# A change to a kernel

A Trainium2 kernel in raw Bass. Each change is traced through the code before it is run; then its result is given, and at the end why.

## The inputs

From the reference program:

~~~python
kernel_name = 'mk_flamingo_gated_d1_seqx_r4_95a286'
~~~

The reference program's inputs, by name, type and shape:

~~~text
x: float32 [8, 512, 256]
ctx_1024: float32 [8, 512, 256]
g_xattn: float32 [1]
g_ffn: float32 [1]
L0_xattn_Wq: float32 [256, 256]
L0_xattn_bq: float32 [256]
L0_xattn_Wk: float32 [256, 256]
L0_xattn_bk: float32 [256]
L0_xattn_Wv: float32 [256, 256]
L0_xattn_bv: float32 [256]
L0_xattn_Wo: float32 [256, 256]
L0_xattn_bo: float32 [256]
L0_ffn_clip_x: float32 [1]
L0_ffn_clip_down: float32 [1]
L0_ffn_w_gate: float32 [704, 256]
L0_ffn_w_up: float32 [704, 256]
L0_ffn_w_down: float32 [256, 704]
~~~

## The kernel

This version passes the check below. Parts that the changes do not touch are left out, as marked.

~~~python
from contextlib import ExitStack
import numpy as np
import concourse.bass as bass
from concourse import mybir
F32 = mybir.dt.float32
BF16 = mybir.dt.bfloat16
I16 = mybir.dt.int16
ALU = mybir.AluOpType
ACT = mybir.ActivationFunctionType
AX = mybir.AxisListType
B, S, D = 8, 512, 256
H, HD = 16, 16
INNER = 704
P = 128
NT = B * S // P
TPB = S // P
KC = D // P
# ... lines 18 to 26 left out
EPS = 1e-5
QMAX = 127.0
MAGIC = 12582912.0
SCALE = HD ** -0.5
NI = INNER // P
REST = INNER - NI * P
NIC = NI + 1
NROW = 2 * NIC + KC * NIC * P // D
PAIRS = NT // 8
SLOTS = 2 * NI + 1
DMA = 16
def over_batches(eng, body, count, peel_last, peel_first=1):
    for b in range(peel_first):
        body(b)
    with eng.Fori(peel_first, count - 1 if peel_last else count) as b:
        body(b)
    if peel_last:
        body(count - 1)
def wait_if(eng, sem, value):
    if not isinstance(value, int) or value > 0:
        eng.wait_ge(sem, value)
def is_first(b):
    return isinstance(b, int) and b == 0
def beyond_second(b):
    return not isinstance(b, int) or b >= 2
def is_last(b):
    return isinstance(b, int) and b == B - 1
def build(nc, a, scratch, out_dram):
    top = ExitStack()
    with top:
        def sb(stack, name, shape, dt=F32):
            return stack.enter_context(nc.sbuf_tensor(name, shape, dt))
        def ps(stack, name, shape, dt=F32):
            return stack.enter_context(nc.psum_tensor(name, shape, dt))
        def sem(name):
            return top.enter_context(nc.semaphore(name))
        X = sb(top, "X", [P, NT, D])
# ... lines 64 to 71 stand in the diff
        onesf = sb(top, "onesf", [P, P])
        gates = sb(top, "gates", [P, 4])
        tanhg = sb(top, "tanhg", [P, 2])
        clipe = sb(top, "clipe", [P, 2])
        clips = sb(top, "clips", [P, 2])
        bo_b = sb(top, "bo_b", [P, D])
        wf = sb(top, "wf", [P, NROW, D])
        wfq = sb(top, "wfq", [P, NROW, D], BF16)
        wd = wf[:, 2 * NIC:NROW, :].rearrange("p r n -> p (r n)").rearrange("p (c n) -> p c n", c=KC)
        wdq = wfq[:, 2 * NIC:NROW, :].rearrange("p r n -> p (r n)").rearrange("p (c n) -> p c n", c=KC)
        wmax = sb(top, "wmax", [P, NROW])
        wscale = sb(top, "wscale", [P, NROW])
        winv = sb(top, "winv", [P, NROW])
        WD = NROW - KC
        wgT = sb(top, "wgT", [P, KC, NIC * P], BF16)
        wuT = sb(top, "wuT", [P, KC, NIC * P], BF16)
# ... lines 88 to 106 stand in the diff
                      [(mean[:, cols], tmp[0][:], half, ALU.mult),
                       (tmp[3][:], tmp[1][:], quarter, ALU.mult),
                       (tmp[4][:], tmp[2][:], per, ALU.mult)],
# ... lines 110 to 126 stand in the diff
        wo_raw = sb(mid, "wo_raw", [P, KC, D])
        bv_col = sb(mid, "bv_col", [P, KC])
        bv_rep = sb(mid, "bv_rep", [P, KC, P])
        bo_raw = sb(mid, "bo_raw", [P, D])
        q6 = [sb(mid, f"q6_{g}", [ROWS + MROWS, HPU, S], BF16) for g in range(UPB)]
        k6 = [sb(mid, f"k6_{g}", [ROWS + MROWS, HPU, S], BF16) for g in range(UPB)]
        parts = sb(mid, "parts", [P, 4, 3, S], BF16)
        unit_in = [sem(f"unit_in{g}") for g in range(UPB)]
        NLOAD = 2 * NTERM * DMA
        def load_unit(sp, b, g, which=(0, 1)):
            both = ((k6[g], TERMS_K, 2), (q6[g], TERMS_Q, 0))
            for dst, terms, c0 in (both[w] for w in which):
                for t, n in enumerate(terms):
                    src = scratch[n, c0 + g // 2, (g % 2) * 64:(g % 2) * 64 + 64, bass.ds(b * S, S)]
                    sp.dma_start(dst[t * HD:(t + 1) * HD, :, :], src.rearrange("(h d) t -> d h t", d=HD)).then_inc(unit_in[g], DMA)
        work = sb(mid, "work", [P, 4, 2, S])
        bias = sb(mid, "bias", [P, 4])
        cs = sb(mid, "cs", [P, 2, S])
        stA = ExitStack()
# ... lines 146 to 154 stand in the diff
        v_ps = ps(psA, "v_ps", [P, TPB, D])
        k_ps = ps(psA, "k_ps", [P, 2, S])
        bias_in = sem("bias_in")
        x0_in = sem("x0_in")
# ... lines 159 to 162 left out
        gate_in = sem("gate_in")
        late_in = sem("late_in")
        const_ready = sem("const_ready")
        tanh_ready = sem("tanh_ready")
# ... lines 167 to 172 stand in the diff
        xnT_ready = sem("xnT_ready")
        v_ready = sem("v_ready")
        v_kept = sem("v_kept")
        qk_ready = sem("qk_ready")
# ... lines 177 to 183 stand in the diff
        stored = [sem(f"stored{i}") for i in range(4)]
        NSTORE = 3 * DMA
        def rope(dve, b, i):
# ... lines 187 to 192 stand in the diff
            o = i + 1 - 2 * h
            nc.vector.scalar_tensor_tensor(work[:, i, 1, :], src[:, 1 - h, :], bias[:, o:o + 1], cs[:, 1, :], ALU.add, ALU.mult).then_inc(rot_ready, 1)
        def rope_sum(eng, ns, b, i):
# ... lines 196 to 220 stand in the diff
        CONSTS = 5
        with nc.Block() as block:
            @block.sync
            def _(sp):
                ctx_v = a["ctxT"].rearrange("(c p) t -> p c t", p=P)
                x_v = a["x"].rearrange("(t p) d -> p t d", p=P)
# ... lines 227 to 252 stand in the diff
                sp.dma_start(wv[:], a["wvT"].rearrange("(c p) n -> p c n", p=P)).then_inc(v_in, DMA)
# ... lines 254 to 263 stand in the diff
                        sp.dma_start(wf[lo:lo + REST, row + NI, :], a[name][NI * P:INNER, :]).then_inc(late_in, DMA)
                wd_v = a["w_down"].rearrange("(c p) n -> p c n", p=P)
                sp.dma_start(wd[:, :, 0:INNER], wd_v).then_inc(late_in, DMA)
                sp.dma_start(wd[:, :, INNER:NIC * P], wd_v[:, :, NI * P:INNER]).then_inc(late_in, DMA)
# ... lines 268 to 291 stand in the diff
                    pe.wait_ge(xn_ready, TPB * (b + 1))
                    for c in range(KC):
                        if not is_first(b):
                            pe.wait_ge(xnT_ready, KC * (b - 1) + c + 1)
                        for t in range(TPB):
                            last = nc.tensor.transpose(xT_ps[:, c, t * P:(t + 1) * P], xn[:, t, c * P:(c + 1) * P], ident[:])
                        last.then_inc(xT_ready, 1)
                    if is_first(b):
                        pe.wait_ge(v_in, DMA)
                    for j in range(2):
                        if not is_first(b):
# ... lines 303 to 309 stand in the diff
                    else:
                        pe.wait_ge(rot_ready, 4 * (b - 1) + 4)
                    for m in range(2):
                        for c in range(KC):
                            if m == 0:
# ... lines 315 to 321 stand in the diff
                    act.wait_ge(shift_ready, b + 1)
                    wait_if(act, xT_ready, KC * b)
# ... lines 324 to 330 stand in the diff
                            mid_part(act, b - 1, i)
                        for i in (2, 3):
                            hi_part(act, b - 1, i)
                    for c in range(KC):
                        act.wait_ge(xT_ready, KC * b + c + 1)
                        if c == 0:
                            wait_if(act, qk_ready, 2 * b)
                        nc.scalar.activation(xnT[:, c, :], xT_ps[:, c, :], ACT.Copy).then_inc(xnT_ready, 1)
                    if not is_first(b):
                        for i in (2, 3):
                            mid_part(act, b - 1, i)
                    for j in range(2):
                        act.wait_ge(v_ready, 2 * b + j + 1)
                        nc.scalar.activation(V[:, bass.ds(TPB * b + 2 * j, 2), :], v_ps[:, 2 * j:2 * j + 2, :], ACT.Copy).then_inc(v_kept, 1)
                    for i in (0, 1):
                        hi_part(act, b, i)
                    if not is_last(b):
                        normalise(b + 1)
                normalise(0)
                over_batches(act, body, B, True, 2)
                act.wait_ge(gate_in, DMA)
                nc.scalar.activation(tanhg[:], gates[:, 0:2], ACT.Tanh).then_inc(tanh_ready, 1)
                nc.scalar.activation(clipe[:], gates[:, 2:4], ACT.Exp, scale=-1.0).then_inc(tanh_ready, 1)
            @block.vector
# ... lines 355 to 362 stand in the diff
                        for i in (2, 3):
# ... lines 364 to 407 stand in the diff
                    nc.gpsimd.memset(ln_const[:, i, :], value).then_inc(ln_const_ready, 1)
                for m, value in ((ident, 0.0), (identb, 0.0), (onesf, 1.0)):
                    nc.gpsimd.memset(m[:], value).then_inc(const_ready, 1)
                pool.wait_ge(const_ready, 3)
# ... lines 412 to 424 stand in the diff
        prob = [sb(stB, f"prob{i}", [P, HPU, S]) for i in range(2)]
        v_u = [sb(stB, f"v_u{i}", [P, TPB, HPU, 32]) for i in range(2)]
        negm = [sb(stB, f"negm{i}", [P, HPU * TPB]) for i in range(2)]
        msplit = [sb(stB, f"msplit{i}", [P, 2, HPU * TPB], BF16) for i in range(2)]
        mrow = [sb(stB, f"mrow{i}", [2 * HPU * TPB, P], BF16) for i in range(2)]
        oT = sb(stB, "oT", [P, S])
        recip = sb(stB, "recip", [P, TPB, HPU])
        attn = sb(stB, "attn", [P, TPB, D])
        attnT = sb(stB, "attnT", [P, 2, 2, KC, P])
        diag = sb(stB, "diag", [P, KC, P])
# ... lines 435 to 463 left out
        w_int = sem("w_int")
        wT_ready = sem("wT_ready")
        wT_kept = sem("wT_kept")
        diag_ready = sem("diag_ready")
# ... lines 468 to 470 left out
        woT_ready = sem("woT_ready")
# ... lines 472 to 476 left out
        def wait_bank_read(eng, read, u, i):
            n = 16 * u + i
            back = {0: 4, 1: 2, 2: 4, 15: 2}.get(i, 3)
            if not isinstance(n, int) or n >= back:
                eng.wait_ge(read, n - back + 1)
# ... lines 482 to 486 left out
        with nc.Block() as block:
            @block.sync
            def _(sp):
                def max_rows(n, g):
                    sp.wait_ge(mrow_ready, n + 1)
                    for i in range(MROWS):
                        sp.dma_start(q6[g][ROWS + i:ROWS + i + 1, :, :].rearrange("o h (t p) -> o (h t) p", p=P),
                                     mrow[g % 2][i * HPU * TPB:(i + 1) * HPU * TPB, :]).then_inc(mrow_in[g], DMA)
                def body(b):
                    for g in range(UPB):
                        u = UPB * b + g
                        nb, ng = (b + 1, g - 1) if g else (b, 3)
                        if not (is_last(b) and g):
                            if not (is_first(b) and g == 0):
                                sp.wait_ge(st_ready, 16 * u)
                            load_unit(sp, nb, ng)
                        if not (is_last(b) and g == 3):
                            max_rows(u + 1, (g + 1) % UPB)
# ... lines 505 to 508 left out
                for i in range(4):
                    sp.wait_ge(stored[i], B * NSTORE)
                over_batches(sp, body, B, True)
            @block.tensor
            def _(pe):
# ... lines 514 to 551 left out
                def weight_transpose(n):
                    pe.wait_ge(w_int, 1)
# ... lines 554 to 558 left out
                def down_scales():
                    pe.wait_ge(diag_ready, KC)
# ... lines 561 to 578 left out
                def attn_transpose(b, hf):
# ... lines 580 to 588 left out
                    for t in range(2):
                        for c in range(KC):
                            at = (2 * t + c) * P
                            last = nc.tensor.transpose(dst[:, at:at + P], attn[:, 2 * hf + t, c * P:(c + 1) * P], ident[:])
                    last.then_inc(atT_ready, 1)
                def project(b, hf):
# ... lines 595 to 603 left out
                    pe.wait_ge(woT_ready, 1)
# ... lines 605 to 609 left out
                def body(b):
                    for g in range(UPB):
                        u = UPB * b + g
                        mb, mg = (b, g + 2) if g < 2 else (b + 1, g - 2)
                        ahead = not (is_last(b) and g >= 2)
# ... lines 615 to 661 left out
            def _(act):
                def exps(b, g, kt, hs):
                    s = TPB * (UPB * b + g) + kt
                    for h in hs:
# ... lines 666 to 668 left out
                        nc.scalar.activation(prob[kt % 2][:, h, :], st_ps[bank(HPU * kt + h)][:], ACT.Exp, scale=SCALE).then_inc(exp_done, 1)
                def take_max(b, g):
                    act.wait_ge(maxT_ready, UPB * b + g + 2)
                    nc.scalar.activation(mrow[(g + 1) % 2][:], misc_ps[0:2 * HPU * TPB, 0:P // 2].bitcast(BF16), ACT.Copy).then_inc(mrow_ready, 1)
                def take_out(b, g):
# ... lines 674 to 677 left out
                    nc.scalar.activation(oT[:], pv_ps[:], ACT.Copy).then_inc(oT_ready, 1)
                def take_attn(b, hf):
                    act.wait_ge(atT_ready, 2 * (b - 1) + hf + 1)
                    src = mx_ps[0] if is_tail(b) and hf else misc_ps
                    nc.scalar.activation(attnT[:, hf].rearrange("p t c q -> p (t c q)"), src[:], ACT.Copy).then_inc(attnT_ready, 1)
                def body(b):
                    for g in range(UPB):
                        for kt in range(TPB):
                            if kt == 1 and not (is_first(b) and g == 0):
                                take_out(b, g)
                            exps(b, g, kt, (0, 1))
                            if kt == 1 and not (is_last(b) and g == 3):
                                take_max(b, g)
                            if kt >= 2 and g == 1 and not is_first(b):
                                take_attn(b, kt - 2)
                            exps(b, g, kt, (2, 3))
# ... lines 694 to 706 left out
            def _(dve):
                def maxima(b, g, h, qts):
                    for qt in qts:
                        n = 16 * (UPB * b + g) + 4 * h + qt
                        dve.wait_ge(mx_ready, n + 1)
                        nc.vector.tensor_reduce(negm[g % 2][:, h * TPB + qt:h * TPB + qt + 1], mx_ps[bank(TPB * h + qt)][:], op=ALU.max,
                                                axis=AX.X, negate=True).then_inc(mx_read, 1)
# ... lines 714 to 723 left out
                def residual(b, hf):
# ... lines 725 to 728 left out
                    nc.vector.tensor_tensor(xt, src.rearrange("p (t d) -> p t d", t=2), xt, ALU.add).then_inc(x1_ready, 1)
                def x1_statistics(b, hf):
                    dve.wait_ge(x1_ready, 2 * (b - 1) + hf + 1)
                    for t in range(2):
                        T = TPB * (b - 1) + 2 * hf + t
                        nc.vector.bn_stats(stats[:, bass.ds(T, 1), :].rearrange("p o s -> p (o s)"),
                                           X[:, bass.ds(T, 1), :].rearrange("p o d -> p (o d)")).then_inc(stats_ready[1], 1)
                def x1_normalise(b):
                    dve.wait_ge(ln_ready[1], b + 1)
                    for t in range(TPB):
                        T = TPB * b + t
                        nc.vector.tensor_scalar(V[:, bass.ds(T, 1), :].rearrange("p o d -> p (o d)"), X[:, bass.ds(T, 1), :].rearrange("p o d -> p (o d)"),
                                                mean[:, bass.ds(T, 1)], rstd[:, bass.ds(T, 1)], ALU.subtract, ALU.mult).then_inc(xn_done, 1)
# ... lines 742 to 744 left out
                def body(b):
                    for g in range(UPB):
                        mb, mg = (b, g + 2) if g < 2 else (b + 1, g - 2)
                        ahead = not (is_last(b) and g >= 2)
                        for kt in range(TPB):
                            if ahead:
                                maxima(mb, mg, kt, (0, 1))
                            if kt == 0 and not (is_first(b) and g < 2):
                                normalise(b, g)
                            if kt == 2 and g >= 2 and not is_first(b):
                                residual(b, g - 2)
                            if ahead:
                                maxima(mb, mg, kt, (2, 3))
                            if kt == 3 and g >= 2 and not is_first(b):
                                x1_statistics(b, g - 2)
                            if g == 1 and kt == 2 and beyond_second(b):
                                x1_largest(b - 2)
                            if is_first(b):
                                weight_maxima(TPB * g + kt)
                            if is_last(b) and g >= 2 and 4 * (g - 2) + kt < NWT:
                                keep_weights(4 * (g - 2) + kt)
                            if is_last(b) and g == 3 and kt == 1:
                                dve.wait_ge(ds_ready, 1)
                                nc.vector.tensor_scalar(dscale[:], mx_ps[1][:, 0:D], tanhg[:, 1:2], None, ALU.mult).then_inc(ds_read, 1)
                pieces = [(wgT[:].rearrange("p c (i q) -> p (c i) q", q=P), 0, 12), (wuT[:].rearrange("p c (i q) -> p (c i) q", q=P), 12, 24),
                          (wdT[:].rearrange("p i (c q) -> p (i c) q", q=P), 24, 36)]
                def weight_maxima(n):
                    if n == 0:
                        dve.wait_ge(late_in, 11 * DMA)
                    if n < 12:
                        nc.vector.tensor_reduce(wmax[:, n:n + 1], wf[:, n, :], op=ALU.max, axis=AX.X, apply_absolute_value=True).then_inc(w_step, 1)
                    elif n < 12 + KC:
                        i = n - 12
                        nc.vector.tensor_reduce(wmax[:, WD + i:WD + i + 1], wd[:, i, 0:INNER], op=ALU.max, axis=AX.X,
                                                apply_absolute_value=True).then_inc(w_step, 1)
                    elif n == 14:
                        dve.wait_ge(w_step, 2 * NIC + KC)
                        for lo, hi in ((0, 2 * NIC), (WD, NROW)):
                            last = nc.vector.tensor_scalar(wscale[:, lo:hi], wmax[:, lo:hi], 1.0 / QMAX, None, ALU.mult)
                        last.then_inc(w_step, 1)
                        dve.wait_ge(tanh_ready, 2)
                        nc.vector.tensor_scalar(clips[:], clipe[:], 1.0, QMAX, ALU.add, ALU.mult).then_inc(clip_step, 1)
                    else:
                        dve.wait_ge(w_step, 2 * NIC + KC + 1)
                        for lo, hi in ((0, 2 * NIC), (WD, NROW)):
                            last = nc.vector.reciprocal(winv[:, lo:hi], wscale[:, lo:hi])
                        last.then_inc(w_step, 1)
                        dve.wait_ge(clip_step, 1)
                        nc.vector.reciprocal(clips[:], clips[:])
                def keep_weights(n):
                    dve.wait_ge(wT_ready, n + 1)
                    for dst, lo, hi in pieces:
                        s0, s1 = max(lo, 8 * n), min(hi, 8 * n + 8)
# ... lines 798 to 812 stand in the diff
                    maxima(0, 1, h, range(TPB))
                dve.wait_ge(bo_ready, 1)
                nc.vector.tensor_scalar(bo_b[:], bo_b[:], tanhg[:, 0:1], None, ALU.mult).then_inc(bo_ready, 1)
                body(0)
                body(1)
                with dve.Fori(2, B - 1) as b:
# ... lines 819 to 827 left out
                ln_moments(nc.vector, dve, 1, B - 1)
                x1_normalise(B - 1)
                x1_largest(B - 1)
            @block.gpsimd
            def _(pool):
# ... lines 833 to 840 stand in the diff
                pool.wait_ge(v_blank, 2)
                for i in range(2):
                    nc.gpsimd.memset(v_u[i][:, :, :, HD:HD + 1], 1.0).then_inc(v_blank, 1)
                def split_max(b, g):
                    u = UPB * b + g
                    pool.wait_ge(mx_read, 16 * u + 16)
                    if not (is_first(b) and g < 2):
                        pool.wait_ge(maxT_ready, u - 1)
                    nc.gpsimd.tensor_tensor(msplit[g % 2][:, 0, :], negm[g % 2][:], onesf[:, 0:HPU * TPB], ALU.mult).then_inc(msplit_step, 1)
                    pool.wait_ge(msplit_step, u + 1)
                    nc.gpsimd.tensor_tensor(msplit[g % 2][:, 1, :], negm[g % 2][:], msplit[g % 2][:, 0, :], ALU.subtract).then_inc(msplit_ready, 1)
                def unit_values(b, g):
                    u = UPB * b + g
                    if not (is_first(b) and g < 2):
# ... lines 855 to 866 stand in the diff
                            x1_normalise(b - 2)
                        if g == 2:
                            for t in range(TPB):
                                xt = X[:, bass.ds(TPB * b + t, 1), :].rearrange("p o d -> p (o d)")
                                last = nc.gpsimd.tensor_tensor(xt, xt, bo_b[:], ALU.add)
                            last.then_inc(xb_ready, 1)
                def x1_normalise(b):
                    pool.wait_ge(ln_ready[1], b + 1)
                    tiles = bass.ds(TPB * b, TPB)
                    m, s = (v[:, tiles].unsqueeze(2).broadcast_to([P, TPB, D]) for v in (mean, rstd))
                    nc.gpsimd.tensor_tensor(V[:, tiles, :], X[:, tiles, :], m, ALU.subtract).then_inc(xn_step, 1)
                    pool.wait_ge(xn_step, b + 1)
                    nc.gpsimd.tensor_tensor(V[:, tiles, :], V[:, tiles, :], s, ALU.mult).then_inc(xn_done, TPB)
                pool.wait_ge(v_blank, 4)
                unit_values(0, 0)
# ... lines 882 to 898 stand in the diff
                body(B - 1)
                ln_moments(nc.gpsimd, pool, 1, B - 2)
                for b in (B - 2, B - 1):
                    ln_power(pool, 1, b)
# ... lines 903 to 968 left out
        def wait_product(eng, p, s):
            if s in BY_POOL:
                eng.wait_ge(hg_ready, NPOOL * p + BY_POOL.index(s) + 1)
            else:
                eng.wait_ge(hv_ready, NDVE * p + sum(t not in BY_POOL for t in range(s + 1)))
# ... lines 974 to 986 left out
        with nc.Block() as block:
            @block.tensor
            def _(pe):
                def spread(n):
                    pe.wait_ge(amax_ready, n + 1)
                    nc.tensor.transpose(spread_ps, amax[:, n:n + 1].broadcast_to([P, P]), ident[:]).then_inc(spread_ready, 1)
# ... lines 993 to 1055 left out
            def _(act):
                def body(p):
                    for s, (ck, c) in enumerate(SLOT):
                        act.wait_ge(gu_ready, SLOTS * p + s + 1)
                        up, us = ring_user(p, s, UR)
                        if not no_slot(up):
                            wait_product(act, up, us)
                        nc.scalar.activation(sil[s % UR], g_ps[s % GR], ACT.Silu, scale=gscale[:, c:c + 1]).then_inc(sil_ready, 1)
                        if s in BY_POOL:
                            j = BY_POOL.index(s)
                            bp, bj = ring_user(p, j, UBR, NPOOL)
                            if not no_slot(bp):
                                act.wait_ge(hg_ready, NPOOL * bp + bj + 1)
                            nc.scalar.activation(upb[j % UBR], u_ps[s % UR], ACT.Copy, scale=gscale[:, NIC + c:NIC + c + 1]).then_inc(upb_ready, 1)
                        if s == 7 and not last_pair(p):
                            keep_chunk(p + 1)
                def keep_chunk(p):
                    act.wait_ge(xqT_ready, 2 * p + 1)
                    nc.scalar.activation(xqT[0], xqT_ps, ACT.Copy).then_inc(xqT_kept[0], 1)
# ... lines 1075 to 1115 left out
                def body(p):
                    for s, (ck, c) in enumerate(SLOT):
                        if s not in BY_POOL:
                            n = SLOTS * p + s
                            dve.wait_ge(sil_ready, n + 1)
                            nc.vector.scalar_tensor_tensor(hst[:, bass.ds(n, 1), :].rearrange("p o t -> p (o t)"), u_ps[s % UR],
                                                           gscale[:, NIC + c:NIC + c + 1], sil[s % UR], ALU.mult, ALU.mult).then_inc(hv_ready, 1)
                        if s in LARGEST:
                            back, j = LARGEST[s]
                            if not no_slot(p - back):
                                largest(p - back, j)
                        if s == 2:
                            keep_chunk(p)
                        if not last_pair(p):
                            if s == 3:
                                clip_x(p + 1, 0)
                            if s == 7:
                                clip_x(p + 1, 1)
# ... lines 1134 to 1231 left out
~~~

## The check

Each version is built for the chip and then run in the instruction-level simulator with its race detector on. The run must end, and the outputs must be finite and agree with the reference within bounds. A version can fail by a data race, a semaphore race, a deadlock, NaN or inf, wrong values, a read of memory that it has not written, or a refusal by the build. The simulator fills memory that was never written with NaN and refuses most reads of bytes that still belong to an earlier tile.

## Change 1, to the kernel above

~~~diff
--- before.py
+++ after.py
@@ -64,8 +64,6 @@
         V = sb(top, "V", [P, NT, D])
         stats = sb(top, "stats", [P, NT, 6])
         mean = sb(top, "mean", [P, NT])
-        negmean = sb(top, "negmean", [P, NT])
-        shift = sb(top, "shift", [P, NT])
         rstd = sb(top, "rstd", [P, NT])
         ident = sb(top, "ident", [P, P])
         identb = sb(top, "identb", [P, P], BF16)
@@ -88,19 +86,19 @@
         wdT = sb(top, "wdT", [P, NIC, D], BF16)
         xmax = sb(top, "xmax", [P, B])
         dscale = sb(top, "dscale", [P, D])
-        LN_CONST = (0.5, 0.25, 1.0 / D, EPS, -0.5)
+        LN_CONST = (0.5, 0.25, 1.0 / D, EPS, -0.5, -1.0)
         ln_const = sb(top, "ln_const", [P, len(LN_CONST), TPB])
         ln_tmp = [[sb(top, f"ln_tmp{k}_{i}", [P, TPB]) for i in range(8)] for k in range(2)]
         ln_const_ready = sem("ln_const_ready")
         stats_ready = [sem("x_stats"), sem("x1_stats")]
         ln_step = [sem("ln_step_x"), sem("ln_step_x1")]
         ln_ready = [sem("ln_ready_x"), sem("ln_ready_x1")]
-        LN_STEPS = [10, 9]
+        LN_STEPS = 9
         def ln_moments(ns, eng, k, b):
             eng.wait_ge(stats_ready[k], TPB * (b + 1))
             tmp, step = ln_tmp[k], ln_step[k]
             cols = bass.ds(TPB * b, TPB)
-            half, quarter, per, eps, neg_half = (ln_const[:, i, :] for i in range(len(LN_CONST)))
+            half, quarter, per, eps = (ln_const[:, i, :] for i in range(4))
             levels = [[(tmp[0][:], stats[:, cols, 1], stats[:, cols, 4], ALU.add),
                        (tmp[1][:], stats[:, cols, 1], stats[:, cols, 4], ALU.subtract),
                        (tmp[2][:], stats[:, cols, 2], stats[:, cols, 5], ALU.add)],
@@ -110,17 +108,15 @@
                       [(tmp[5][:], tmp[3][:], tmp[1][:], ALU.mult),
                        (tmp[6][:], tmp[4][:], eps, ALU.add)],
                       [(tmp[7][:], tmp[5][:], tmp[6][:], ALU.add)]]
-            if k == 0:
-                levels[1].append((negmean[:, cols], tmp[0][:], neg_half, ALU.mult))
             done = 0
             for level in levels:
                 if done:
-                    eng.wait_ge(step, LN_STEPS[k] * b + done)
+                    eng.wait_ge(step, LN_STEPS * b + done)
                 for out, x0, x1, op in level:
                     ns.tensor_tensor(out, x0, x1, op).then_inc(step, 1)
                 done += len(level)
         def ln_power(eng, k, b):
-            eng.wait_ge(ln_step[k], LN_STEPS[k] * (b + 1))
+            eng.wait_ge(ln_step[k], LN_STEPS * (b + 1))
             nc.gpsimd.tensor_tensor(rstd[:, bass.ds(TPB * b, TPB)], ln_tmp[k][7][:], ln_const[:, 4, :], ALU.pow).then_inc(ln_ready[k], 1)
         mid = ExitStack()
         woT = sb(mid, "woT", [P, KC, D])
@@ -146,9 +142,15 @@
         wq = sb(stA, "wq", [P, KC, D])
         wk = sb(stA, "wk", [P, KC, D])
         wv = sb(stA, "wv", [P, KC, D])
-        ctx = sb(stA, "ctx", [P, KC, S])
+        ctx = [sb(stA, f"ctx{i}", [P, KC, S]) for i in range(2)]
         xn = sb(stA, "xn", [P, TPB, D])
         xnT = sb(stA, "xnT", [P, KC, S])
+        x_stats = sb(stA, "x_stats", [P, TPB, 6])
+        moments = sb(stA, "moments", [P, TPB, 2])
+        x_spread = sb(stA, "x_spread", [P, TPB])
+        x_rstd = sb(stA, "x_rstd", [P, TPB])
+        negmean = sb(stA, "negmean", [P, TPB])
+        shift = sb(stA, "shift", [P, TPB])
         psA = ExitStack()
         xT_ps = ps(psA, "xT_ps", [P, KC, S])
         q_ps = ps(psA, "q_ps", [P, 2, S])
@@ -167,6 +169,9 @@
         clip_step = sem("clip_step")
         w_step = sem("w_step")
         ctx_in = [sem(f"ctx_in{i}") for i in range(2)]
+        x_stats_ready = sem("x_stats_ready")
+        moments_ready = sem("moments_ready")
+        x_spread_step = sem("x_spread_step")
         shift_ready = sem("shift_ready")
         xn_ready = sem("xn_ready")
         xT_ready = sem("xT_ready")
@@ -177,7 +182,6 @@
         rot_ready = sem("rot_ready")
         roped = sem("roped")
         roped_last = sem("roped_last")
-        hi_ready = sem("hi_ready")
         r1_ready = sem("r1_ready")
         mid_ready = sem("mid_ready")
         lo_ready = sem("lo_ready")
@@ -187,6 +191,7 @@
             h = i % 2
             dve.wait_ge(qk_ready, 2 * b + i // 2 + 1)
             if not is_first(b):
+                dve.wait_ge(mid_ready, 4 * (b - 1) + i + 1)
                 dve.wait_ge(lo_ready, 4 * (b - 1) + i + 1)
             src = (k_ps, q_ps)[i // 2]
             nc.vector.scalar_tensor_tensor(work[:, i, 0, :], src[:, h, :], bias[:, i:i + 1], cs[:, 0, :], ALU.add, ALU.mult)
@@ -196,25 +201,32 @@
             eng.wait_ge(rot_ready, 4 * b + i + 1)
             ns.tensor_tensor(work[:, i, 0, :], work[:, i, 0, :], work[:, i, 1, :], ALU.add if i % 2 else ALU.subtract)\
                 .then_inc(roped_last if i == 3 else roped, 1)
+        def top_half(w):
+            return w.bitcast(BF16).rearrange("p (s two) -> p s two", two=2)[:, :, 1]
+        def wait_roped(eng, b, i):
+            if i == 3:
+                eng.wait_ge(roped_last, b + 1)
+            else:
+                eng.wait_ge(roped, 3 * b + i + 1)
         def hi_part(act, b, i):
-            if i == 3:
-                act.wait_ge(roped_last, b + 1)
-            else:
-                act.wait_ge(roped, 3 * b + i + 1)
+            wait_roped(act, b, i)
             if not is_first(b):
                 act.wait_ge(stored[i], NSTORE * b)
-            nc.scalar.activation(parts[:, i, 0, :], work[:, i, 0, :], ACT.Copy).then_inc(hi_ready, 1)
-        def rest_part(dve, b, i):
-            dve.wait_ge(hi_ready, 4 * b + i + 1)
-            nc.vector.tensor_tensor(work[:, i, 1, :], work[:, i, 0, :], parts[:, i, 0, :], ALU.subtract).then_inc(r1_ready, 1)
+            nc.scalar.activation(parts[:, i, 0, :], top_half(work[:, i, 0, :]), ACT.Copy)
+        def rest_part(eng, ns, b, i):
+            wait_roped(eng, b, i)
+            ns.tensor_tensor(work[:, i, 1, :], work[:, i, 0, :], top_half(work[:, i, 0, :]), ALU.subtract).then_inc(r1_ready, 1)
         def mid_part(act, b, i):
             act.wait_ge(r1_ready, 4 * b + i + 1)
-            nc.scalar.activation(parts[:, i, 1, :], work[:, i, 1, :], ACT.Copy).then_inc(mid_ready, 1)
+            nc.scalar.activation(parts[:, i, 1, :], top_half(work[:, i, 1, :]), ACT.Copy).then_inc(mid_ready, 1)
         def lo_part(pool, b, i):
-            pool.wait_ge(mid_ready, 4 * b + i + 1)
-            nc.gpsimd.tensor_tensor(parts[:, i, 2, :], work[:, i, 1, :], parts[:, i, 1, :], ALU.subtract).then_inc(lo_ready, 1)
+            pool.wait_ge(r1_ready, 4 * b + i + 1)
+            if not is_first(b):
+                pool.wait_ge(stored[i], NSTORE * b)
+            nc.gpsimd.tensor_tensor(parts[:, i, 2, :], work[:, i, 1, :], top_half(work[:, i, 1, :]), ALU.subtract).then_inc(lo_ready, 1)
         scr_rows = scratch.rearrange("n (w c) f t -> n w (c f) t", w=2).rearrange("n w (h e d) t -> n w e h d t", e=2, d=HD // 2)
         def store(sp, b, i):
+            sp.wait_ge(mid_ready, 4 * b + i + 1)
             sp.wait_ge(lo_ready, 4 * b + i + 1)
             for n in range(3):
                 sp.dma_start(scr_rows[n, 1 - i // 2, i % 2, :, :, bass.ds(b * S, S)], parts[:, i, n, :]).then_inc(stored[i], DMA)
@@ -227,26 +239,26 @@
                 def load_x(b, arrived):
                     tiles = bass.ds(TPB * b, TPB)
                     sp.dma_start(X[:, tiles, :], x_v[:, tiles, :]).then_inc(arrived, DMA)
-                def load_ctx(b, hf):
-                    at = hf * 2 * P
-                    if not is_first(b):
-                        sp.wait_ge(v_ready, 2 * (b - 1) + hf + 1)
-                    sp.dma_start(ctx[:, :, at:at + 2 * P], ctx_v[:, :, bass.ds(b * S + at, 2 * P)]).then_inc(ctx_in[hf], DMA)
-                def body(b, unit=None):
+                def load_ctx(b):
+                    if b >= 2:
+                        sp.wait_ge(v_ready, 2 * (b - 1))
+                    sp.dma_start(ctx[b % 2][:], ctx_v[:, :, b * S:(b + 1) * S]).then_inc(ctx_in[b % 2], DMA)
+                UNITS = {3: (0, 0), 4: (0, 1), 5: (1, 0), 6: (1, 1)}
+                def body(b):
                     for i in range(3):
                         store(sp, b - 1, i)
-                    if not is_last(b):
-                        for hf in range(2):
-                            load_ctx(b + 1, hf)
-                    store(sp, b - 1, 3)
-                    if unit is not None:
-                        load_unit(sp, 0, unit)
-                    else:
+                    if b + 2 < B:
+                        load_ctx(b + 2)
                         sp.wait_ge(x_in, DMA * (b + 1))
                         load_x(b + 2, x_in)
+                    store(sp, b - 1, 3)
+                    if b == 3:
+                        for i in range(4):
+                            sp.wait_ge(stored[i], NSTORE)
+                    if b in UNITS:
+                        load_unit(sp, 0, UNITS[b][0], (UNITS[b][1],))
                 sp.dma_start(wk[:], a["wkT"].rearrange("(c p) n -> p c n", p=P)).then_inc(k_in, DMA)
-                for hf in range(2):
-                    load_ctx(0, hf)
+                load_ctx(0)
                 load_x(0, x0_in)
                 sp.dma_start(bias[:], a["bkq"]).then_inc(bias_in, DMA)
                 sp.dma_start(cs[:], a["rope"]).then_inc(bias_in, DMA)
@@ -254,10 +266,10 @@
                 sp.dma_start(wq[:], a["wqT"].rearrange("(c p) n -> p c n", p=P)).then_inc(q_in, DMA)
                 load_x(1, x_in)
                 sp.dma_start(gates[:], a["gates"].partition_broadcast(P)).then_inc(gate_in, DMA)
-                for hf in range(2):
-                    load_ctx(1, hf)
+                load_ctx(1)
                 sp.wait_ge(x_in, DMA)
                 load_x(2, x_in)
+                load_ctx(2)
                 for row, name in ((0, "w_gate"), (NIC, "w_up")):
                     sp.dma_start(wf[:, row:row + NI, :], a[name][0:NI * P, :].rearrange("(c p) n -> p c n", p=P)).then_inc(late_in, DMA)
                     for lo in (0, REST):
@@ -268,24 +280,20 @@
                 sp.dma_start(wo_raw[:], a["woT"].rearrange("(c p) n -> p c n", p=P)).then_inc(late_in, DMA)
                 sp.dma_start(bo_raw[:], a["bo"].partition_broadcast(P)).then_inc(late_in, DMA)
                 sp.dma_start(bv_col[:], a["bv_col"]).then_inc(late_in, DMA)
-                for b in range(1, B - 2):
+                for b in range(1, B):
                     body(b)
-                for i in range(4):
-                    sp.wait_ge(stored[i], NSTORE)
-                body(B - 2, 0)
-                body(B - 1, 1)
             @block.tensor
             def _(pe):
-                def body(b):
-                    for hf in range(2):
-                        pe.wait_ge(ctx_in[hf], DMA * (b + 1))
+                def body(pair, odd):
+                    b = 2 * pair + odd
+                    pe.wait_ge(ctx_in[odd], DMA * (pair + 1))
                     if is_first(b):
                         pe.wait_ge(k_in, DMA)
                     else:
                         pe.wait_ge(rot_ready, 4 * (b - 1) + 2)
                     for m in range(2):
                         for c in range(KC):
-                            last = nc.tensor.matmul(k_ps[:, m, :], wk[:, c, m * P:(m + 1) * P], ctx[:, c, :], start=(c == 0), stop=(c == KC - 1))
+                            last = nc.tensor.matmul(k_ps[:, m, :], wk[:, c, m * P:(m + 1) * P], ctx[odd][:, c, :], start=(c == 0), stop=(c == KC - 1))
                     last.then_inc(qk_ready, 1)
                     if is_first(b):
                         pe.wait_ge(const_ready, CONSTS)
@@ -303,7 +311,7 @@
                             pe.wait_ge(v_kept, 2 * (b - 1) + j + 1)
                         for t in (2 * j, 2 * j + 1):
                             for c in range(KC):
-                                last = nc.tensor.matmul(v_ps[:, t, :], ctx[:, c, t * P:(t + 1) * P], wv[:, c, :], start=(c == 0), stop=(c == KC - 1))
+                                last = nc.tensor.matmul(v_ps[:, t, :], ctx[odd][:, c, t * P:(t + 1) * P], wv[:, c, :], start=(c == 0), stop=(c == KC - 1))
                         last.then_inc(v_ready, 1)
                     if is_first(b):
                         pe.wait_ge(q_in, DMA)
@@ -315,7 +323,11 @@
                                 pe.wait_ge(xnT_ready, KC * b + c + 1)
                             last = nc.tensor.matmul(q_ps[:, m, :], wq[:, c, m * P:(m + 1) * P], xnT[:, c, :], start=(c == 0), stop=(c == KC - 1))
                     last.then_inc(qk_ready, 1)
-                over_batches(pe, body, B, False)
+                for odd in range(2):
+                    body(0, odd)
+                with pe.Fori(1, B // 2) as pair:
+                    for odd in range(2):
+                        body(pair, odd)
             @block.scalar
             def _(act):
                 def normalise(b):
@@ -324,7 +336,7 @@
                     for t in range(TPB):
                         T = TPB * b + t
                         nc.scalar.activation(xn[:, t, :], X[:, bass.ds(T, 1), :].rearrange("p o d -> p (o d)"), ACT.Identity,
-                                             bias=shift[:, bass.ds(T, 1)], scale=rstd[:, bass.ds(T, 1)]).then_inc(xn_ready, 1)
+                                             bias=shift[:, t:t + 1], scale=x_rstd[:, t:t + 1]).then_inc(xn_ready, 1)
                 def body(b):
                     if not is_first(b):
                         for i in (0, 1):
@@ -355,8 +367,11 @@
             def _(dve):
                 def statistics(b, ts):
                     for t in ts:
-                        nc.vector.bn_stats(stats[:, bass.ds(TPB * b + t, 1), :].rearrange("p o s -> p (o s)"),
-                                           X[:, bass.ds(TPB * b + t, 1), :].rearrange("p o d -> p (o d)")).then_inc(stats_ready[0], 1)
+                        nc.vector.bn_stats(x_stats[:, t, :], X[:, bass.ds(TPB * b + t, 1), :].rearrange("p o d -> p (o d)")).then_inc(x_stats_ready, 1)
+                def x_moments():
+                    for t in range(TPB):
+                        last = nc.vector.bn_aggr(moments[:, t, :], x_stats[:, t, :])
+                    last.then_inc(moments_ready, 1)
                 def body(b):
                     ahead = not is_last(b)
                     if not is_first(b):
@@ -364,44 +379,50 @@
                             rope(dve, b - 1, i)
                     if ahead:
                         dve.wait_ge(x_in, DMA * (b + 1))
+                        dve.wait_ge(shift_ready, b + 1)
                         statistics(b + 1, (0, 1))
                     if not is_first(b):
                         rope_sum(dve, nc.vector, b - 1, 3)
                     if ahead:
                         statistics(b + 1, (2, 3))
+                        dve.wait_ge(x_stats_ready, TPB * (b + 2))
                     if not is_first(b):
                         for i in (2, 3):
-                            rest_part(dve, b - 1, i)
+                            rest_part(dve, nc.vector, b - 1, i)
+                    if ahead:
+                        x_moments()
                     for i in (0, 1):
                         rope(dve, b, i)
-                    if ahead:
-                        dve.wait_ge(ln_ready[0], b + 1)
-                        ln_moments(nc.vector, dve, 0, b + 1)
                     for i in (0, 1):
-                        rest_part(dve, b, i)
-                dve.wait_ge(ln_const_ready, len(LN_CONST))
+                        rest_part(dve, nc.vector, b, i)
                 dve.wait_ge(x0_in, DMA)
                 statistics(0, range(TPB))
-                ln_moments(nc.vector, dve, 0, 0)
+                dve.wait_ge(x_stats_ready, TPB)
+                x_moments()
                 dve.wait_ge(bias_in, 2 * DMA)
                 over_batches(dve, body, B, True, 2)
+                for i in (2, 3):
+                    rope(dve, B - 1, i)
             @block.gpsimd
             def _(pool):
                 def scale_and_shift(b):
-                    ln_power(pool, 0, b)
-                    pool.wait_ge(ln_ready[0], b + 1)
-                    cols = bass.ds(TPB * b, TPB)
-                    nc.gpsimd.tensor_tensor(shift[:, cols], negmean[:, cols], rstd[:, cols], ALU.mult).then_inc(shift_ready, 1)
+                    pool.wait_ge(moments_ready, b + 1)
+                    if not is_first(b):
+                        pool.wait_ge(xn_ready, TPB * b)
+                    nc.gpsimd.tensor_tensor(x_spread[:], moments[:, :, 1], ln_const[:, 3, :], ALU.add).then_inc(x_spread_step, 1)
+                    nc.gpsimd.tensor_tensor(negmean[:], moments[:, :, 0], ln_const[:, 5, :], ALU.mult).then_inc(x_spread_step, 1)
+                    pool.wait_ge(x_spread_step, 3 * b + 2)
+                    nc.gpsimd.tensor_tensor(x_rstd[:], x_spread[:], ln_const[:, 4, :], ALU.pow).then_inc(x_spread_step, 1)
+                    pool.wait_ge(x_spread_step, 3 * b + 3)
+                    nc.gpsimd.tensor_tensor(shift[:], negmean[:], x_rstd[:], ALU.mult).then_inc(shift_ready, 1)
                 def body(b):
                     if not is_first(b):
                         lo_part(pool, b - 1, 0)
                         rope_sum(pool, nc.gpsimd, b - 1, 2)
-                        lo_part(pool, b - 1, 1)
-                        lo_part(pool, b - 1, 2)
-                    rope_sum(pool, nc.gpsimd, b, 0)
-                    if not is_first(b):
-                        lo_part(pool, b - 1, 3)
-                    rope_sum(pool, nc.gpsimd, b, 1)
+                        for i in (1, 2, 3):
+                            lo_part(pool, b - 1, i)
+                    for i in (0, 1):
+                        rope_sum(pool, nc.gpsimd, b, i)
                     if not is_last(b):
                         scale_and_shift(b + 1)
                 for i, value in enumerate(LN_CONST):
@@ -412,13 +433,14 @@
                 for m in (ident, identb):
                     nc.gpsimd.affine_select(out=m[:], in_=m[:], compare_op=ALU.not_equal, fill=1.0, base=0,
                                             pattern=[[-1, P]], channel_multiplier=1).then_inc(const_ready, 1)
+                pool.wait_ge(ln_const_ready, len(LN_CONST))
                 scale_and_shift(0)
                 pool.wait_ge(shift_ready, 1)
                 for g in range(UPB):
                     last = nc.gpsimd.memset(k6[g][ROWS:ROWS + MROWS, :, :], 1.0)
                 last.then_inc(const_ready, 1)
                 pool.wait_ge(const_ready, CONSTS + 1)
-                over_batches(pool, body, B, True)
+                over_batches(pool, body, B, True, 2)
         psA.close()
         stA.close()
         stB = ExitStack()
@@ -798,15 +820,8 @@
                         if s0 < s1:
                             last = nc.vector.tensor_copy(dst[:, s0 - lo:s1 - lo, :], mx_bf[n % 2][:, s0 - 8 * n:s1 - 8 * n, :])
                     last.then_inc(wT_kept, 1)
-                for i in (2, 3):
-                    rope(dve, B - 1, i)
                 for h in range(HPU):
                     maxima(0, 0, h, range(TPB))
-                    if h == 0:
-                        rope_sum(dve, nc.vector, B - 1, 3)
-                    if h == 1:
-                        for i in (2, 3):
-                            rest_part(dve, B - 1, i)
                 dve.wait_ge(wobv_ready, 1)
                 nc.vector.tensor_tensor(bo_b[:], misc_ps[:, 0:D], bo_raw[:], ALU.add).then_inc(bo_ready, 1)
                 for h in range(HPU):
@@ -833,8 +848,11 @@
                 for c in range(KC):
                     nc.gpsimd.tensor_tensor(bv_rep[:, c, :], onesf[:], bv_col[:, c:c + 1].broadcast_to([P, P]), ALU.mult).then_inc(bv_ready, 1)
                 lo_part(pool, B - 1, 0)
-                rope_sum(pool, nc.gpsimd, B - 1, 2)
-                for i in (1, 2, 3):
+                for i in (2, 3):
+                    rope_sum(pool, nc.gpsimd, B - 1, i)
+                lo_part(pool, B - 1, 1)
+                for i in (2, 3):
+                    rest_part(pool, nc.gpsimd, B - 1, i)
                     lo_part(pool, B - 1, i)
                 for i in range(2):
                     nc.gpsimd.memset(v_u[i][:, :, :, HD:32], 0.0).then_inc(v_blank, 1)
@@ -855,12 +873,30 @@
                         pool.wait_ge(pv_done, TPB * (u - 1))
                     src = V[:, bass.ds(TPB * b, TPB), g * HPU * HD:(g + 1) * HPU * HD].rearrange("p t (h d) -> p t h d", d=HD)
                     nc.gpsimd.tensor_copy(v_u[g % 2][:, :, :, 0:HD], src).then_inc(v_unit, 1)
+                def prepare_weights(g):
+                    if g == 0:
+                        nc.gpsimd.tensor_tensor(woT[:], wo_raw[:], tanhg[:, 0:1].unsqueeze(2).broadcast_to([P, KC, D]), ALU.mult).then_inc(woT_ready, 1)
+                        pool.wait_ge(w_step, 2 * NIC + KC + 2)
+                    if g < 2:
+                        for i in range(NIC * g, NIC * (g + 1)):
+                            nc.gpsimd.tensor_scalar(wf[:, i, :], wf[:, i, :], winv[:, i:i + 1], MAGIC, ALU.mult, ALU.add)
+                    if g == 2:
+                        for c in range(KC):
+                            nc.gpsimd.tensor_tensor(diag[:, c, :], ident[:], wscale[:, WD + c:WD + c + 1].broadcast_to([P, P]), ALU.mult).then_inc(diag_ready, 1)
+                        for c in range(KC):
+                            last = nc.gpsimd.tensor_scalar(wd[:, c, :], wd[:, c, :], winv[:, WD + c:WD + c + 1], MAGIC, ALU.mult, ALU.add)
+                        last.then_inc(w_step, 1)
+                    if g == 3:
+                        pool.wait_ge(w_step, 2 * NIC + KC + 3)
+                        nc.gpsimd.tensor_scalar(wfq[:], wf[:], -MAGIC, 1.0, ALU.add, ALU.mult).then_inc(w_int, 1)
                 def body(b):
                     for g in range(UPB):
                         if not (is_last(b) and g == 3):
                             nb, ng = (b, g + 1) if g < 3 else (b + 1, 0)
                             split_max(nb, ng)
                             unit_values(nb, ng)
+                        if isinstance(b, int) and b == 1:
+                            prepare_weights(g)
                         if g == 0 and beyond_second(b):
                             ln_moments(nc.gpsimd, pool, 1, b - 2)
                             ln_power(pool, 1, b - 2)
@@ -882,17 +918,6 @@
                 split_max(0, 0)
                 pool.wait_ge(bo_ready, 2)
                 body(0)
-                pool.wait_ge(w_step, 2 * NIC + KC + 2)
-                for i in range(2 * NIC):
-                    nc.gpsimd.tensor_scalar(wf[:, i, :], wf[:, i, :], winv[:, i:i + 1], MAGIC, ALU.mult, ALU.add)
-                nc.gpsimd.tensor_tensor(woT[:], wo_raw[:], tanhg[:, 0:1].unsqueeze(2).broadcast_to([P, KC, D]), ALU.mult).then_inc(woT_ready, 1)
-                for c in range(KC):
-                    nc.gpsimd.tensor_tensor(diag[:, c, :], ident[:], wscale[:, WD + c:WD + c + 1].broadcast_to([P, P]), ALU.mult).then_inc(diag_ready, 1)
-                for c in range(KC):
-                    last = nc.gpsimd.tensor_scalar(wd[:, c, :], wd[:, c, :], winv[:, WD + c:WD + c + 1], MAGIC, ALU.mult, ALU.add)
-                last.then_inc(w_step, 1)
-                pool.wait_ge(w_step, 2 * NIC + KC + 3)
-                nc.gpsimd.tensor_scalar(wfq[:], wf[:], -MAGIC, 1.0, ALU.add, ALU.mult).then_inc(w_int, 1)
                 body(1)
                 with pool.Fori(2, B - 1) as b:
                     body(b)
~~~

### Trace

1. Hunks in order.
- `negmean`, `shift` leave the top stack.
- `LN_CONST` gains -1.0; `LN_STEPS` becomes 9 and the `k == 0` level goes.
- `ctx` becomes two buffers; `x_stats`, `moments`, `x_spread`, `x_rstd`, `negmean`, `shift` enter `stA`; three semaphores are added.
- `hi_ready` goes; `rope` also waits `mid_ready`; `top_half` replaces the rounded split; `lo_part` waits `r1_ready` and `stored`; `store` waits `mid_ready`.
- SP: `load_ctx` per batch, `UNITS` at b = 3..6.
- PE: loop over pairs.
- ACT: `shift[:, t:t+1]`, `x_rstd`.
- DVE: `bn_aggr` moments, and `rope(B-1, 2/3)` moved into block one.
- Pool: new `scale_and_shift`, order of sums, peel 2, tail work, `prepare_weights` spread over batch 1.

2. Space. `ctx` grows by 2*512*4 = 4096 bytes per partition. Stage A's own tensors come to about 6144 + 8192 + 4096 + 4096 = 22.5 KB. Stage B's larger printed ones are prob 16384, v_u 4096, oT 2048, attn 4096, attnT 4096, diag 1024, about 31.7 KB on the same base. Stage B is unchanged while the base shrinks by 240 bytes, so stage A stays below a stage that already fits.

3. `ln_moments`, now only for x1. Level sizes are 3, 3, 2, 1 = 9 and `LN_STEPS` is 9. `half, quarter, per, eps` take indices 0..3, `ln_power` takes index 4 (-0.5), and the new code takes index 5 (-1.0). Consistent.

4. Statistics. `statistics(0)` brings `x_stats_ready` to 4, and `x_moments` follows a wait for 4. Body(0) writes four more after `shift_ready >= 1` and waits 8; body(6) waits `TPB * 8` = 32. Can `x_stats` be overwritten while `bn_aggr` reads it? `shift_ready >= b+1` follows Pool's wait `moments_ready >= b+1`, incremented by the last `bn_aggr` of that batch. Ordered. `moments` is rewritten after the same `shift_ready`, and Pool's two readers of it lie behind `x_spread_step >= 3b+2`. Ordered. `bn_aggr` gives mean and variance, which match the old `1/D` formula.

5. `scale_and_shift(b)`. Writing `x_rstd` and `shift` requires ACT's reads of b-1 to be over: `pool.wait_ge(xn_ready, TPB * b)` says so. `negmean` is read by the previous shift instruction, and ACT waited for that `shift_ready` before its `xn_ready`. Steps per batch are 2 + 1 = 3, so 3b+2 and 3b+3 are exact. `ln_const` is covered by the added wait for 6. The operands are SBUF [P, 4], so Pool can take them.

6. ctx. Loads 0 and 1 are unconditional; load 2 waits `v_ready >= 2`, batch 0's last v matmul, after its k matmuls in PE order. Load 3 waits 4, load 7 waits 12. PE waits `ctx_in[odd] >= 16*(pair+1)`: batch 6 is pair 3, wanting 64, the fourth even load. Can two loads be in flight on one semaphore? Load 2 is issued only after `v_ready` 2, which PE reaches after its wait for 16, so no. SP pausing before the late weights cannot block batch 0: its k, v, x and constants are issued earlier.

7. x loads. `load_x(3)` in body(1) waits `x_in >= 32`; the last is `load_x(7)` at b = 5. DVE at b = 6 wants 112 = 7 loads on `x_in`. Right.

8. The split. `top_half` picks bf16 element 1 of each fp32 word, the high half in little-endian order, step 4 bytes. Truncation keeps 8 significant bits; the residual has at most 16, mid takes 8, lo the last 8. Both subtractions are exact. Operands are two SBUF tensors and the output is SBUF, at an address 2-byte aligned for bf16. The quadrants are the same.

9. `hi_part` has no increment. Who orders `parts[:, i, 0, :]` before its store? ACT issues `hi_part(b, i)` before `mid_part(b, i)`: pairs 0, 1 end body(b) and the mids open body(b+1); pairs 2, 3 have hi before the transposes and mid after. The Trainium skill's PSUM page calls the ScalarE queue strict FIFO with updates fired on completion, and `store` waits `mid_ready`. ACT's tail lines are left out, but the old `mid_part` depended on `hi_part` through `hi_ready` and `r1_ready`, so hi already stood first there.

10. Reuse of `work`. `rope(b, i)` overwrites both halves after `mid_ready >= 4(b-1)+i+1` and `lo_ready` likewise. Mid covers ACT's hi read before it; lo follows `r1_ready`, so the rest read is finished. `rest_part` writes `work[i, 1]` after `wait_roped`, so the sum's read is done. Does `mid_part` need a `stored` wait? `hi_part(b, i)` took it earlier on ACT; `lo_part` takes its own.

11. Deadlock, middle trip b = 3. DVE ropes (2,2), (2,3): needs mid and lo of (1,2), (1,3), from ACT body(2) and Pool body(2). Then it waits `shift_ready >= 4`, the end of Pool body(2), needing moments of batch 3 (DVE body(2)), sums (2,0), (2,1), and normalise(2) at the end of ACT body(1). Pool body(2)'s `lo_part(1,3)` wants `stored[3] >= 48`, a store in SP body(1) behind `v_ready >= 4`, batch 1's v. All of these are earlier. DVE then sums (2,3), rests (2,2), (2,3) after Pool's `roped` 9, and ropes (3,0) after ACT's mids at the head of body(3). No cycle. At b = 0 and 1 the peels keep `is_first(b-1)` an integer test.

12. End of block one. `rope(B-1, 2)` waits `qk_ready` 16, `mid_ready` 27, `lo_ready` 27, supplied by PE, ACT and Pool in their body(7). In block two Pool does lo 0, sums 2 and 3, lo 1, then rest/lo 2, rest/lo 3. `r1_ready` now has two incrementers; can Pool's meet ACT's wait for 29 or 30? Pool first waits 30 in `lo_part(B-1, 1)`, so its increments are 31 and 32. `roped_last` reaches 8 by Pool after DVE's seven in block one.

13. Unit loads. At b = 3 SP waits `stored[i] >= 48` for each i. Batch 1's stores are issued only after parts were rewritten past `stored >= 48`, so 48 means batch 0. Unit 0 gets k, q at b = 3, 4; unit 1 at b = 5, 6; the totals on `unit_in` are unchanged and `k6`'s memset rows are disjoint.

14. `prepare_weights`. `woT` is now computed before the `w_step` wait. Is `wo_raw` there? Pool waited `bo_ready >= 2` before body(0); this follows `wobv_ready`, whose name and use with `bo_raw` point to a product of wo and bv (PE's lines are left out). `tanhg` comes from block one, and DVE multiplies by it without a wait already. `w_step` 16 = 12 + 2 + 1 + 1 comes from DVE body(0). Rows 0..5, 6..11, then `wd`, then 17 before `wfq`: complete. PE's `woT_ready` need comes with batch 0's projection in batch 1; Pool before it needs `mx_read` 96 and `pv_done` 16, neither depending on projection. `w_int` and `diag_ready` users are drained by DVE in the last batch.

15. Names. A tensor "x_stats" and a semaphore "x_stats" coexist; the Trainium skill does not say whether the names share a space. No printed line makes it a fault.

16. Weighing. No ordering gap, miscount or cycle was found. The riskiest new access is the store of the hi part without its own semaphore, closed by `sp.wait_ge(mid_ready, 4 * b + i + 1)` behind ACT's FIFO. What remains is the shared name and unseen tail lines. A pass is forecast.

Verdict before the run: it passes the check (chance of passing: 84 in 100).

### Result

The version passed the check.

## Why change 1 passed

A near version failed with a semaphore race:

~~~text
SemaphoreRace: PE (I-268) waits for semaphore $123 ctx_in >= 16, which can be met by SP (I-53) (incremented it to 16) and also by SP (I-61) (incremented it to 32): on hardware the wait may pass after either.
~~~

From that version to this one:

~~~diff
--- before.py
+++ after.py
@@ -169,5 +169,5 @@
         clip_step = sem("clip_step")
         w_step = sem("w_step")
-        ctx_in = sem("ctx_in")
+        ctx_in = [sem(f"ctx_in{i}") for i in range(2)]
         x_stats_ready = sem("x_stats_ready")
         moments_ready = sem("moments_ready")
@@ -243,5 +243,5 @@
                     if b >= 2:
                         sp.wait_ge(v_ready, 2 * (b - 1))
-                    sp.dma_start(ctx[b % 2][:], ctx_v[:, :, b * S:(b + 1) * S]).then_inc(ctx_in, DMA)
+                    sp.dma_start(ctx[b % 2][:], ctx_v[:, :, b * S:(b + 1) * S]).then_inc(ctx_in[b % 2], DMA)
                 UNITS = {3: (0, 0), 4: (0, 1), 5: (1, 0), 6: (1, 1)}
                 def body(b):
@@ -285,6 +285,7 @@
             @block.tensor
             def _(pe):
-                def body(b, odd):
-                    pe.wait_ge(ctx_in, DMA * (b + 1))
+                def body(pair, odd):
+                    b = 2 * pair + odd
+                    pe.wait_ge(ctx_in[odd], DMA * (pair + 1))
                     if is_first(b):
                         pe.wait_ge(k_in, DMA)
@@ -323,9 +324,9 @@
                             last = nc.tensor.matmul(q_ps[:, m, :], wq[:, c, m * P:(m + 1) * P], xnT[:, c, :], start=(c == 0), stop=(c == KC - 1))
                     last.then_inc(qk_ready, 1)
-                body(0, 0)
-                body(1, 1)
+                for odd in range(2):
+                    body(0, odd)
                 with pe.Fori(1, B // 2) as pair:
                     for odd in range(2):
-                        body(2 * pair + odd, odd)
+                        body(pair, odd)
             @block.scalar
             def _(act):
~~~

The place where change 1 could most easily have broken is the context prefetch. `load_ctx(0)` and `load_ctx(1)` are issued with no wait between them, so two DMAs are in flight together.

The line that keeps this right is `.then_inc(ctx_in[b % 2], DMA)`, matched on PE by `pe.wait_ge(ctx_in[odd], DMA * (pair + 1))`. Each semaphore then has one load in flight: load 2 goes out only after `sp.wait_ge(v_ready, 2 * (b - 1))`, that is `v_ready` 2, which PE reaches after its wait for 16 on `ctx_in[0]`. Load 3 waits for 4, after PE's wait for 16 on `ctx_in[1]`.

The near version used one `ctx_in` for both buffers. Its message says the wait for 16 can be met by SP (I-53) or SP (I-61); these are likely the loads of batches 0 and 1. The Trainium skill's DMA page gives the reason: a DMA's engines finish independently and completion is not FIFO per issuing engine, so two DMAs in flight on one semaphore can fill the count before the first has fully landed. PE could then multiply from a `ctx[0]` that is partly unloaded. The rule comes from the message and that page.

On a chip. No chip run of this version is shown, and a pass in the simulator leaves that open.

The trace in hindsight. The forecast was right. Step 6 decided it: it asks whether two loads can be in flight on one semaphore and closes that with the `v_ready` wait, for the even loads; the odd ones close alike, load 3 waiting for 4.
Step 12 holds: `lo_part(B-1, i)` waits 4*7+i+1, which is 30 for i = 1, so Pool's increments of `r1_ready` are 31 and 32 and cannot meet ACT's wait for 29 or 30.
Steps 9 and 14 rested partly on left-out ACT and PE lines, the latter on a guess from the name `wobv_ready`. The pass settles, for the checker, the shared name in step 15 and those tails.

To carry over. When a buffer filled by DMA is doubled so that two loads can be in flight, check that each buffer has its own semaphore, unless every wait counts both loads, and that the next load on it is issued only after the consumer has passed its wait for the previous one or after a wait for the previous load's full increment.
